# A change to a kernel

A Trainium2 kernel in raw Bass. Each change is traced through the code before it is run; then its result is given, and at the end why.

## The inputs

From the reference program:

~~~python
kernel_name = 'mk_gnn_resnorm_d1_gnn_r16_466f2a'
~~~

The reference program's inputs, by name, type and shape:

~~~text
x: float32 [3125, 128]
src: int32 [100000]
dst: int32 [100000]
edge_type_5: int32 [100000]
L0_gnn_W_Q: float32 [5, 8, 128, 16]
L0_gnn_W_K: float32 [5, 8, 128, 16]
L0_gnn_W_V: float32 [5, 8, 128, 16]
L0_gnn_attn_bias: float32 [5, 8]
L0_gnn_out_proj_w: float32 [128, 128]
L0_gnn_out_proj_b: float32 [128]
L0_gnn_ln_gamma: float32 [128]
L0_gnn_ln_beta: float32 [128]
~~~

## The kernel

This version passes the check below. Parts that the changes do not touch are left out, as marked.

~~~python
import concourse.bass as bass
from concourse import mybir
from contextlib import ExitStack
N = 3125
E = 100000
R = 5
H = 8
D = 16
C = 128
NB = 25
NQ = 196
HQ = 98
NT = 4 * NQ
KEYS = N * R
DUP_ROW = KEYS + 128
ROWS = 16128
QW = C + H
AW = C + H
NEG = -1.0e9
FAR = -1.0e30
EPS = 1e-5
SPAN = 24
SLOTS = 64
LC = H + 1
LAG = 23
KR = 26
OR = 25
PF = 3
SEEK = 500
POOL = 11264
TURNS = (2, 5, 8, 11, 14)
NORMS = (5, 6, 7, 13, 14)
FETCH = 2
F32 = mybir.dt.float32
BF16 = mybir.dt.bfloat16
I32 = mybir.dt.int32
U32 = mybir.dt.uint32
ALU = mybir.AluOpType
ACT = mybir.ActivationFunctionType
AX = mybir.AxisListType
def first_quad(b):
    return max(8 * b - 2, 0)
def last_quad(b):
    return min(8 * b + 9, NQ - 1)
def last_block(q):
    return min((16 * q + 58) // 128, NB - 1)
class Own:
    def __init__(self, sems, inc, per):
        self.sems = sems
        self.inc = inc
        self.per = per
    def wait(self, eng, turn):
        n = len(self.sems)
        if n == 1:
            eng.wait_ge(self.sems[0], (turn + 1) * (self.inc * self.per))
        else:
            eng.wait_ge(self.sems[turn % n], (turn // n + 1) * self.inc * self.per)
    def wait_all(self, eng, times):
        for t in range(max(times - len(self.sems), 0), times):
            self.wait(eng, t)
    def end(self, ins, i):
        sem = self.sems[0] if len(self.sems) == 1 else self.sems[i % len(self.sems)]
        for one in ins if isinstance(ins, list) else [ins]:
            one.then_inc(sem, self.inc)
class Counted:
    def __init__(self, sem, per):
        self.sem = sem
        self.per = per
        self.values = []
    def wait(self, eng, turn):
        eng.wait_ge(self.sem, self.values[turn])
    def wait_all(self, eng, times):
        self.wait(eng, times - 1)
    def end(self, ins, i):
        for one in ins if isinstance(ins, list) else [ins]:
            one.then_inc(self.sem, 1)
class Queues:
    def __init__(self, nc, ctx, parent=None):
        self.nc = nc
        self.ctx = ctx
        self.parent = parent
        self.steps = dict(parent.steps) if parent else {}
        names = ("scalar", "vector", "gpsimd", "tensor")
        self.tick = parent.tick if parent else ctx.enter_context(nc.semaphore("tick"))
        self.counts = parent.counts if parent else {k: ctx.enter_context(nc.semaphore("n_" + k)) for k in names}
        self.count = {}
        self.lists = {"sync": [], "scalar": [], "vector": [], "gpsimd": [], "tensor": []}
    def step(self, eng, name, inc, rolled):
        if name in self.steps:
            return
        inc, n, per = (*inc, 1)[:3] if isinstance(inc, tuple) else (inc, 1, 1)
        if inc == 1 and not rolled:
            self.steps[name] = Counted(self.counts[eng], per)
        else:
            self.steps[name] = Own([self.ctx.enter_context(self.nc.semaphore(f"s_{name}_{k}")) for k in range(n)],
                                   inc, per)
    def loop(self, count, body, rolled):
        for eng, name, inc, _, _ in body:
            self.step(eng, name, inc, rolled)
        for key in self.lists:
            mine = [b for b in body if b[0] == key]
            if not mine:
                continue
            if rolled:
                self.lists[key].append((None, mine, count))
            else:
                for i in range(count):
                    for _, name, inc, after, emit in mine:
                        fixed = [a if len(a) == 3 else (a[0], i + a[1]) for a in after]
                        self.lists[key].append((i, name, fixed, lambda e, i=i, emit=emit: emit(e, i)))
    def once(self, eng, name, inc, after, emit):
        self.step(eng, name, inc, False)
        self.lists[eng].append((-1, name, after, lambda e: emit(e, 0)))
    def at(self, eng, name, inc, turn, after, emit):
        self.step(eng, name, inc, False)
        self.lists[eng].append((turn, name, after, emit))
    def number(self):
        self.count = dict(self.parent.count) if self.parent else dict.fromkeys(self.lists, 0)
        for key, entries in self.lists.items():
            for turn, name, *_ in entries:
                if turn is not None and isinstance(self.steps[name], Counted):
                    one = self.steps[name]
                    self.count[key] += one.per
                    assert turn in (-1, len(one.values)), (name, turn, len(one.values))
                    one.values.append(self.count[key])
    def turn(self, eng, mine, i, key):
        for _, name, _, after, emit in mine:
            for a in after:
                if len(a) == 3:
                    self.steps[a[0]].wait_all(eng, a[2])
                elif a[1] == 0 or not isinstance(i, int) or i + a[1] >= 0:
                    self.steps[a[0]].wait(eng, i + a[1])
            if key == "gpsimd":
                eng.sem_inc(self.tick, 1)
            self.steps[name].end(emit(eng, i), i)
# ... lines 136 to 150 left out
class Region:
    def __init__(self, ap):
        self.ap = ap
        self.off = 0
    def take(self, shape, dt=F32, parts=128):
        n = 1
        for k in shape:
            n *= k
        words = n if dt not in (BF16,) else (n + 1) // 2
        a = self.ap[0:parts, self.off:self.off + words]
        self.off += words
        if dt != F32:
            a = a.bitcast(dt)
        names = "abcde"[:len(shape)]
        if len(shape) > 1:
            a = a.rearrange(f"p ({' '.join(names)}) -> p {' '.join(names)}",
                            **{m: k for m, k in zip(names, shape)})
        return a
def build(nc, x, src, dst, typ, wqs, wk, wv, bias, wo, bo, gamma, beta, out):
    ctx = ExitStack()
    with ctx:
        def sb(name, shape, dt=F32):
            return ctx.enter_context(nc.sbuf_tensor(name, shape, dt))
        def ps(name, shape, dt=F32):
            return ctx.enter_context(nc.psum_tensor(name, shape, dt))
        KV = nc.dram_tensor("KVtab", [NB * 640, 2 * C], F32).ap()
        QT = nc.dram_tensor("Qtab", [NB * 640, QW], F32).ap()
        QF = nc.dram_tensor("Qfast", [NB * 640, C], F32).ap()
        MX = nc.dram_tensor("MXtab", [ROWS, H], F32).ap()
        ACC = nc.dram_tensor("ACCtab", [ROWS, AW], F32).ap()
        CT = nc.dram_tensor("Ctab", [NB * 640, 48], BF16).ap()
        LB = [nc.dram_tensor(f"Ltab{b}", [(last_quad(b) - first_quad(b) + 1) * 512, LC], F32).ap() for b in range(NB)]
        ring = sb("ring", [128, KR * 4 * 2 * C])
        pool = sb("pool", [128, POOL])
        wq = sb("wq", [128, R, C])
        xs = sb("xs", [128, NB, C])
        aggT = sb("aggT", [128, NB * 128 + 32])
        hb = sb("hb", [128, 10, C])
        keyf = sb("keyf", [128, NT])
        kvi = sb("kvi", [128, NT], U32)
        relk = sb("relk", [128, NT], BF16)
# ... lines 192 to 196 left out
        beb = sb("beb", [128, C])
        ident = sb("ident", [128, 128])
        identb = sb("identb", [128, 128], BF16)
        pid = sb("pid", [128, 1])
        nk = sb("nk", [128, R, NB])
        io32 = sb("io32", [128, 32], BF16)
        strel = sb("strel", [128, NB], U32)
        n0i = sb("n0i", [1, NQ], I32)
        kbi = sb("kbi", [1, NQ], I32)
        flag = sb("flag", [1, 1], I32)
        pp = [ps(f"pp{i}", [128, 512]) for i in range(8)]
        early = Region(pool[:, :])
        xT = early.take([NB * 128])
        W = early.take([2, R, C])
        stg = early.take([2, R, 2 * C])
        stq = early.take([2, R, QW])
        assert early.off <= POOL
        temp = Region(ring[:, :])
        natd = temp.take([2, 577], I32, HQ)
        nats = temp.take([2, 512], I32, HQ)
        natt = temp.take([2, 512], I32, HQ)
        fd = temp.take([2, 577], F32, HQ)
        fs = temp.take([2, 512], F32, HQ)
        ft = temp.take([2, 512], F32, HQ)
        junk = natd.bitcast(F32)[:, :, 0:576]
        far5 = temp.take([2, 2], I32, 100)
        far5f = temp.take([2, 2], F32, 100)
        cmp1 = temp.take([NB + 1, 200])
        woS = temp.take([C])
        rows = temp.take([NB, SEEK], I32)
        rowsf = rows.bitcast(F32)
        nf = temp.take([NB])
        cnt = temp.take([NB])
        qi = temp.take([NB], U32)
        cnt2 = temp.take([NB])
        stf = temp.take([NB])
        n0f = temp.take([NQ])
        t4 = temp.take([NQ, 4])
        viol = temp.take([4], F32, HQ)
        v196 = temp.take([NQ])
        lim6 = temp.take([NQ])
        v25 = temp.take([2, NB])
        tot = temp.take([8])
        ones = temp.take([1])
        base = temp.take([NB])
        q = Queues(nc, ctx)
        once, loop = q.once, q.loop
        once("gpsimd", "id0", 1, [], lambda e, i: e.memset(ident[:, :], 0.0))
        once("gpsimd", "id", 1, [("id0", None, 1)], lambda e, i: e.affine_select(
            out=ident[:, :], in_=ident[:, :], compare_op=ALU.not_equal, fill=1.0, base=0,
            pattern=[[-1, 128]], channel_multiplier=1))
        once("gpsimd", "pid", 1, [], lambda e, i: e.iota(
# ... lines 249 to 259 left out
        for b in range(NB):
            end = edge
            while end < NQ and last_block(end) == b:
                end += 1
            if end > edge:
                once("gpsimd", "lim6", 1, [], lambda e, i, a=edge, z=end, b=b: e.memset(
                    lim6[:, a:z], float(128 * (b + 1) - 26)))
            edge = end
        once("vector", "nz", 1, [], lambda e, i: e.memset(natd[:, :, :], N))
        once("vector", "nz", 1, [], lambda e, i: e.memset(nats[:, 1, :], 0))
        once("vector", "nz", 1, [], lambda e, i: e.memset(natt[:, 1, :], 0))
        once("vector", "xz", 1, [], lambda e, i: e.memset(xs[:, 24, :], 0.0))
        for c in range(2):
            once("sync", "far", 16, [], lambda e, i, c=c: e.dma_start(
                far5[:, c, :], dst[c * 50000:(c + 1) * 50000].rearrange("(r c) -> r c", c=SEEK)[:, 0:2]))
        once("sync", "nat", 16, [("nz", None, 3)], lambda e, i: e.dma_start(
            natd[0:98, 0, 0:512], dst[0:HQ * 512].rearrange("(r c) -> r c", c=512)))
        once("sync", "nat", 16, [("nz", None, 3)], lambda e, i: e.dma_start(
            natd[0:98, 0, 512:577], dst[512:512 + HQ * 512].rearrange("(r c) -> r c", c=512)[:, 0:65]))
        once("sync", "nat", 16, [("nz", None, 3)], lambda e, i: e.dma_start(
            natd[0:97, 1, 0:512], dst[HQ * 512:195 * 512].rearrange("(r c) -> r c", c=512)))
        once("sync", "nat", 16, [("nz", None, 3)], lambda e, i: e.dma_start(
            natd[0:96, 1, 512:577], dst[99 * 512:195 * 512].rearrange("(r c) -> r c", c=512)[:, 0:65]))
        once("sync", "nat", 16, [("nz", None, 3)], lambda e, i: e.dma_start(
            natd[96:97, 1, 512:577], dst[195 * 512:195 * 512 + 65].rearrange("(r c) -> r c", r=1)))
        once("sync", "nat", 16, [("nz", None, 3)], lambda e, i: e.dma_start(
            natd[97:98, 1, 0:160], dst[195 * 512:E].rearrange("(r c) -> r c", r=1)))
        for t, a in ((nats, src), (natt, typ)):
            once("sync", "nst", 16, [], lambda e, i, t=t, a=a: e.dma_start(
                t[0:98, 0, :], a[0:HQ * 512].rearrange("(r c) -> r c", c=512)))
            once("sync", "nst", 16, [("nz", None, 3)], lambda e, i, t=t, a=a: e.dma_start(
                t[0:97, 1, :], a[HQ * 512:195 * 512].rearrange("(r c) -> r c", c=512)))
            once("sync", "nst", 16, [("nz", None, 3)], lambda e, i, t=t, a=a: e.dma_start(
                t[97:98, 1, 0:160], a[195 * 512:E].rearrange("(r c) -> r c", r=1)))
        once("scalar", "xl", 16, [], lambda e, i: e.dma_start(
            xs[:, 0:24, :], x[0:3072, :].rearrange("(b p) c -> p b c", p=128)))
        once("scalar", "xl", 16, [("xz", None, 1)], lambda e, i: e.dma_start(xs[0:53, 24, :], x[3072:N, :]))
        for k, a in ((0, wk), (1, wv), (2, wqs)):
            for r in range(R):
                once("scalar", "wl" if k < 2 else "wlq", 16, [], lambda e, i, k=k, a=a, r=r: e.dma_start(
                    (wq if k == 2 else W[:, k, :, :])[:, r, :].rearrange("p (k d) -> p k d", d=D), a[r].rearrange("k h d -> h k d")))
        once("scalar", "wlo", 16, [], lambda e, i: e.dma_start(woS[:, :], wo))
        once("scalar", "wlo", 16, [], lambda e, i: e.dma_start(
            bb[:, :, :].rearrange("p r h -> p (r h)"),
            bias.rearrange("r h -> (r h)").partition_broadcast(128)))
        for dst_, a in ((bob, bo), (gab, gamma), (beb, beta)):
            once("scalar", "wlo", 16, [], lambda e, i, d=dst_, a=a: e.dma_start(d[:, :], a.partition_broadcast(128)))
        once("vector", "f5", 1, [("far", None, 2)], lambda e, i: e.tensor_copy(far5f[:, :, :], far5[:, :, :]))
        once("vector", "idb", 1, [("id", None, 1)], lambda e, i: e.tensor_copy(identb[:, :], ident[:, :]))
        for c in range(2):
            once("tensor", "f5b", 1, [("f5", None, 1), ("id", None, 1)], lambda e, i, c=c: e.matmul(
                pp[6][:, c * 100:(c + 1) * 100], far5f[:, c, 0:1].broadcast_to([100, 128]), ident[0:100, 0:100],
                start=True, stop=True))
        once("vector", "cmp", 1, [("f5b", None, 2)], lambda e, i: e.tensor_copy(cmp1[:, 0, :], pp[6][:, 0:200]))
        for b in range(NB):
            once("vector", "cnt", 1, [("cmp", None, 1), ("nf", None, 1)], lambda e, i, b=b: e.tensor_scalar(
                cmp1[:, 1 + b, :], cmp1[:, 0, :], nf[:, b:b + 1], None, ALU.is_lt, op1=ALU.add,
                accum_out=cnt[:, b:b + 1]))
        once("vector", "cnt1", 1, [("cnt", None, NB)], lambda e, i: e.tensor_scalar(
            cnt[:, :], cnt[:, :], -1.0, 0.0, ALU.add, ALU.max))
        once("vector", "qi", 1, [("cnt1", None, 1)], lambda e, i: e.tensor_copy(qi[:, :], cnt[:, :]))
        for b in range(NB):
            once("gpsimd", "rows", (16, 1), [("qi", None, 1)], lambda e, i, b=b: e.indirect_dma_start(
                rows[:, b, :], None, dst.rearrange("(r c) -> r c", c=SEEK),
                bass.IndirectOffsetOnAxis(qi[:, b:b + 1], 0)))
        once("vector", "fd", 1, [("nat", None, 6)], lambda e, i: e.tensor_copy(fd[:, :, :], natd[:, :, :]))
        once("vector", "fs", 1, [("nst", None, 6)], lambda e, i: e.tensor_copy(fs[:, :, :], nats[:, :, :]))
        once("vector", "ft", 1, [("nst", None, 6)], lambda e, i: e.tensor_copy(ft[:, :, :], natt[:, :, :]))
        once("vector", "fkv", 1, [("fs", None, 1), ("ft", None, 1)], lambda e, i: e.scalar_tensor_tensor(
            fs[:, :, :], fs[:, :, :], 5.0, ft[:, :, :], ALU.mult, ALU.add))
        once("vector", "fk", 1, [("fkv", None, 1), ("fd", None, 1)], lambda e, i: e.scalar_tensor_tensor(
            ft[:, :, :], fd[:, :, 0:512], 5.0, ft[:, :, :], ALU.mult, ALU.add))
        def turn(name, plane, need, before):
            for c in range(2):
                for j in range(4):
                    once("tensor", name, 1, [(need, None, 1), ("id", None, 1)] + before,
                         lambda e, i, c=c, j=j: e.transpose(
                             pp[6 + c][:, j * HQ:(j + 1) * HQ], plane[:, c, j:512:4], ident[0:HQ, 0:HQ]))
        def turned(c):
            return pp[6 + c][:, 0:4 * HQ].rearrange("p (j r) -> p r j", j=4)
        def place(t, c):
            return t[:, c * 4 * HQ:(c + 1) * 4 * HQ].rearrange("p (r j) -> p r j", j=4)
        def first_nodes():
            for c in range(2):
                once("tensor", "tn0", 1, [("fd", None, 1), ("id", None, 1)], lambda e, i, c=c: e.matmul(
                    pp[7][:, c * HQ:(c + 1) * HQ], fd[:, c, 0:1].broadcast_to([HQ, 128]), ident[0:HQ, 0:HQ],
                    start=True, stop=True))
        once("vector", "n0f", 1, [("tn0", None, 2)], lambda e, i: e.tensor_copy(n0f[:, :], pp[7][:, 0:NQ]))
        once("vector", "n0i", 1, [("n0f", None, 1)], lambda e, i: e.tensor_copy(n0i[:, :], n0f[0:1, :]))
        once("vector", "kbi", 1, [("n0f", None, 1)], lambda e, i: e.tensor_scalar(
            kbi[:, :], n0f[0:1, :], 5.0, None, ALU.mult))
        once("vector", "v1", 1, [("fd", None, 1)], lambda e, i: e.scalar_tensor_tensor(
            junk[:, :, :], fd[:, :, 1:577], 1.0, fd[:, :, 0:576], ALU.mult, ALU.is_lt, accum_out=viol[:, 0:1]))
# ... lines 353 to 372 left out
        once("vector", "relk", 1, [("pad", None, 1), ("t4", None, 1)], lambda e, i: e.tensor_tensor(
            relk[:, :], cmp1.rearrange("p a b -> p (a b)")[:, 0:NT], t4.rearrange("p a b -> p (a b)"), ALU.add))
        def violations():
            once("tensor", "vt", 1, [("v1", None, 1), ("v2", None, 1), ("v3r", None, 1), ("ones", None, 1),
                                     ("keyf", None, 2)],
                 lambda e, i: e.matmul(pp[7][0:1, 256:260], ones[0:HQ, :], viol[:, :], start=True, stop=True))
        once("vector", "tot", 1, [("vt", None, 1)], lambda e, i: e.tensor_copy(tot[0:1, 0:4], pp[7][0:1, 256:260]))
# ... lines 380 to 389 left out
        once("vector", "stf", 1, [("seek", None, NB), ("cnt1", None, 1)], lambda e, i: e.scalar_tensor_tensor(
            stf[:, :], cnt[:, :], float(SEEK), cnt2[:, :], ALU.mult, ALU.add))
        once("vector", "v4", 1, [("stf", None, 1), ("base", None, 1)], lambda e, i: e.tensor_tensor(
            v25[:, 0, :], stf[:, :], base[:, :], ALU.subtract))
# ... lines 394 to 402 left out
        once("vector", "totr", 1, [("v5r", None, 1), ("v6r", None, 1), ("tot1", None, 1)], lambda e, i: e.tensor_reduce(
            tot[0:1, 6:7], tot[0:1, 0:6], AX.X, ALU.add))
        once("vector", "flag", 1, [("totr", None, 1)], lambda e, i: e.tensor_scalar(
            flag[:, :], tot[0:1, 6:7], 0.0, None, ALU.is_gt))
        def lift(e, b, out_, w, r0, r1):
            return e.matmul(out_, xT[:, b * 128:(b + 1) * 128],
                            w[:, r0:r1, :].rearrange("p r c -> p (r c)"), start=True, stop=True)
        def parts(ap):
            return ap.rearrange("p (r c) -> p r c", c=C)
        def turn_x(b):
            at("tensor", "xt", 1, b, [("xl", None, 2), ("id", None, 1), ("xtc", b - 1)],
               lambda e: e.transpose(pp[5][:, 0:128], xs[:, b, :], ident[:, :]))
            at("scalar", "xtc", 1, b, [("xt", b)], lambda e: e.activation(
                xT[:, b * 128:(b + 1) * 128], pp[5][:, 0:128], ACT.Copy))
        at = q.at
        once("tensor", "wg", 1, [("id", None, 1)],
             lambda e, i: e.transpose(pp[5][:, 0:128], ident[:, :], ident[:, :]))
        q.lists["tensor"].insert(0, q.lists["tensor"].pop())
        first_nodes()
        turn_x(0)
        for b in range(NB):
            if b + 1 < NB:
                turn_x(b + 1)
            at("tensor", "pa", 1, b, [("xtc", b), ("wl", None, 10), ("pk0", b - 2)],
               lambda e, b=b: lift(e, b, pp[b % 2][:, :], W[:, 0, :, :], 0, 4))
            at("scalar", "pk0", 1, b, [("pa", b), ("tabk", b - 2)], lambda e, b=b: e.activation(
                stg[:, b % 2, 0:4, 0:C], parts(pp[b % 2][:, :]), ACT.Copy))
            at("tensor", "pb", 1, b, [("pk1", b - 2)], lambda e, b=b: lift(e, b, pp[2 + b % 2][:, :], W[:, 1, :, :], 0, 4))
            at("scalar", "pk1", 1, b, [("pb", b), ("tabk", b - 2)], lambda e, b=b: e.activation(
                stg[:, b % 2, 0:4, C:2 * C], parts(pp[2 + b % 2][:, :]), ACT.Copy))
            at("tensor", "pc", 1, b, [("pk2", b - 1)], lambda e, b=b: [
                lift(e, b, pp[4][:, 0:C], W[:, 0, :, :], 4, 5), lift(e, b, pp[4][:, C:2 * C], W[:, 1, :, :], 4, 5)][1])
            at("scalar", "pk2", 1, b, [("pc", b), ("tabk", b - 2)], lambda e, b=b: e.activation(
                stg[:, b % 2, 4, :], pp[4][:, 0:2 * C], ACT.Copy))
            at("sync", "tabk", (16, 2), b, [("pk0", b), ("pk1", b), ("pk2", b)], lambda e, b=b: e.dma_start(
                KV[b * 640:(b + 1) * 640, :].rearrange("(p r) c -> p (r c)", r=R),
                stg[:, b % 2, :, :].rearrange("p r c -> p (r c)")))
            if b == TURNS[0]:
                turn("tn", fd, "fd", [("cmp", None, 1), ("n0f", None, 1)])
            elif b == TURNS[1]:
                turn("tv", fs, "fkv", [("reln", None, 2)])
            elif b == TURNS[2]:
                turn("tk", ft, "fk", [("kvi", None, 2)])
            elif b == TURNS[3]:
                violations()
            elif b == TURNS[4]:
                once("tensor", "pfree", 1, [("wlo", None, 5), ("tot", None, 1)],
                     lambda e, i: e.transpose(pp[7][:, 0:128], woS[:, :], ident[:, :]))
        once("vector", "woT", 1, [("pfree", None, 1)], lambda e, i: e.tensor_copy(woT[:, :], pp[7][:, 0:128]))
        slow = Queues(nc, ctx, q)
        for s in range(2):
            slow.once("vector", "stb", 1, [("wlo", None, 5)],
                      lambda e, i, s=s: e.tensor_copy(stq[:, s, :, C:QW], bb[:, :, :]))
        slow.loop(NB, [
            ("tensor", "pd", 1, [("wlq", None, 5), ("pk0", None, NB), ("pk1", None, NB), ("pk2", None, NB), ("pq0", -2)],
             lambda e, b: lift(e, b, pp[b % 2][:, :], wq, 0, 4)),
            ("scalar", "pq0", 1, [("pd", 0), ("tabq", -2)], lambda e, b: e.activation(
                stq[:, b % 2, 0:4, 0:C], parts(pp[b % 2][:, :]), ACT.Copy, scale=0.25)),
            ("tensor", "pe", 1, [("pq1", -2)], lambda e, b: lift(e, b, pp[2 + b % 2][:, 0:C], wq, 4, 5)),
            ("vector", "pq1", 1, [("pe", 0), ("tabq", -2)], lambda e, b: e.tensor_scalar(
                stq[:, b % 2, 4, 0:C], pp[2 + b % 2][:, 0:C], 0.25, None, ALU.mult)),
            ("sync", "tabq", (16, 2), [("pq0", 0), ("pq1", 0), ("stb", None, 2)], lambda e, b: e.dma_start(
                QT[b * 640:(b + 1) * 640, :].rearrange("(p r) c -> p (r c)", r=R),
                stq[:, b % 2, :, :].rearrange("p r c -> p (r c)"))),
# ... lines 467 to 474 left out
        def run(key, e):
# ... lines 476 to 486 left out
            with e.Else():
                quick.emit(key, e)
                if key == "sync":
                    for name, n in quick.ends:
                        quick.steps[name].wait_all(e, n)
            if key == "sync":
                q.steps["tabk"].wait_all(e, NB)
        @block.sync
        def _(e):
            run("sync", e)
        @block.scalar
        def _(e):
            run("scalar", e)
        @block.vector
        def _(e):
            run("vector", e)
        @block.gpsimd
        def _(e):
            run("gpsimd", e)
        @block.tensor
        def _(e):
            run("tensor", e)
def general(q, pp, v):
    once, loop = q.once, q.loop
    KV, QT, MX, ACC = v["KV"], v["QT"], v["MX"], v["ACC"]
    keyf, kvi, ident, pid, aggT = (v[k] for k in ("keyf", "kvi", "ident", "pid", "aggT"))
    room = Region(v["ring"][:, :])
    def sb(name, shape, dt=F32):
        return room.take(shape[1:], dt)
# ... lines 516 to 533 left out
    L = sb("g_L", [128, NT * H])
# ... lines 535 to 542 left out
    X = sb("g_X", [128, H, 128])
    mx = sb("g_mx", [128, H])
    ex = sb("g_ex", [128, H])
    EV = sb("g_EV", [128, AW])
    up = sb("g_up", [128, AW])
    KR, LB0, LB1, TT = pp[0][:, 0:128], pp[1], pp[2], pp[3][:, 0:AW]
    at = bass.ds
    def gather(buf, tab, idx):
        return lambda e, i: e.indirect_dma_start(buf[:, :], None, tab, bass.IndirectOffsetOnAxis(idx[:, 0:1], 0))
    def scatter(buf, tab, idx):
        return lambda e, i: e.indirect_dma_start(tab, bass.IndirectOffsetOnAxis(idx[:, 0:1], 0), buf[:, :], None)
    def row_of(col):
        return lambda e, i: e.matmul(KR, col[:, 0:1].broadcast_to([128, 128]), ident[:, :], start=True, stop=True)
    def spread(e, i):
        for h in range(H):
            last = e.matmul((LB0, LB1)[h // 4][:, (h % 4) * 128:(h % 4 + 1) * 128],
                            lg[:, h:h + 1].broadcast_to([128, 128]), ident[:, :], start=True, stop=True)
        return last
# ... lines 561 to 666 left out
def finish(q, pp, v):
    loop = q.loop
    xs, aggT, woT, bob, gab, beb, out = (v[k] for k in ("xs", "aggT", "woT", "bob", "gab", "beb", "out"))
# ... lines 670 to 676 left out
    q.once("vector", "feps", 1, [], lambda e, i: e.memset(epst[:, :], EPS))
    def stats(p, src, before):
        return [
            ("vector", f"{p}bs", 1, before, lambda e, b: e.bn_stats(st[:, b % 2, :], src(b))),
            ("vector", f"{p}ba", 1, [(f"{p}bs", 0)], lambda e, b: e.bn_aggr(mv[:, b % 2, :], st[:, b % 2, :])),
            ("scalar", f"{p}sq", 1, [(f"{p}ba", 0), ("feps", None, 1)], lambda e, b: e.activation(
                sd[:, b % 2:b % 2 + 1], mv[:, b % 2, 1:2], ACT.Sqrt, bias=epst[:, 0:1])),
            ("vector", f"{p}rc", 1, [(f"{p}sq", 0)], lambda e, b: e.reciprocal(
                sd[:, b % 2:b % 2 + 1], sd[:, b % 2:b % 2 + 1])),
            ("vector", f"{p}nm", 1, [(f"{p}rc", 0)], lambda e, b: e.tensor_scalar(
                src(b), src(b), mv[:, b % 2, 0:1], sd[:, b % 2:b % 2 + 1], ALU.subtract, ALU.mult)),
        ]
# ... lines 689 to 705 left out
def fast(q, pp, v):
    q.ends = []
    at = q.at
    ring, xs, aggT, hb, keyf, kvi, relk, reln = (
        v[k] for k in ("ring", "xs", "aggT", "hb", "keyf", "kvi", "relk", "reln"))
    woT, bb, bob, gab, beb, identb, nk, io32, strel, n0i, kbi = (
        v[k] for k in ("woT", "bb", "bob", "gab", "beb", "identb", "nk", "io32", "strel", "n0i", "kbi"))
    wq, ident = v["wq"], v["ident"]
    pid, KV, QF, CT, LB, out = (v[k] for k in ("pid", "KV", "QF", "CT", "LB", "out"))
# ... lines 715 to 719 left out
    X = room.take([2, H, SLOTS])
# ... lines 721 to 729 left out
    LR = sb("LR", [128, KR, 4, LC])
# ... lines 731 to 747 left out
    at("vector", "npid", 1, 0, [("pid", None, 1)], lambda e: e.tensor_scalar(
        npid[:, :], pid[:, :], -1.0, None, ALU.mult))
    at("vector", "one", 1, 0, [], lambda e: e.memset(one[:, :], 1.0))
    at("vector", "onesr", 1, 0, [], lambda e: e.memset(onesr[:, :], 1.0))
# ... lines 752 to 754 left out
    def values(e, key, table, what, k):
        if k % 8 == 0 or (key, what) not in regs:
            base = k - k % 8
            n = min(8, NQ - base)
            if (key, what) not in regs:
                regs[key, what] = [e.alloc_register(f"{what}{m}") for m in range(8)]
            e.load(regs[key, what][:n], table[0:1, base:base + n])
        top = (N - 1) * (5 if table is kbi else 1)
        return e.snap(regs[key, what][k % 8], min_val=0, max_val=top)
    def gathers(k):
        def emit(e):
            return [e.indirect_dma_start(
                kv[:, k % KR, j, :], None, KV, bass.IndirectOffsetOnAxis(kvi[:, 4 * k + j:4 * k + j + 1], 0))
                for j in range(4)]
        at("gpsimd", "kv", (16, 6, 4), k, [("tabk", None, NB), ("woT", None, 1), ("av", k - KR), ("prod", k - KR), ("kv", k - 6)]
           , emit)
    def spread(k):
        def emit(e):
            for j in range(4):
                last = e.matmul(pp[0][:, j * C:(j + 1) * C],
                                relk[:, 4 * k + j:4 * k + j + 1].broadcast_to([128, 128]), identb[:, :],
                                start=True, stop=True)
            return last
        at("tensor", "bc", 1, k, [("relk", None, 1), ("idb", None, 1), ("pk0", None, NB), ("abs", k - 1)], emit)
        at("scalar", "abs", 1, k, [("bc", k), ("npid", 0), ("oh2", k - 2), ("tabk", None, NB)],
           lambda e: e.activation(ab[:, k % 2, :], pp[0][:, :], ACT.Abs, bias=npid[:, 0:1]))
        at("scalar", "oh1", 1, k, [("abs", k), ("one", 0), ("qe", k - 2)],
           lambda e: e.activation(ohf[:, k % 2, :], ab[:, k % 2, :], ACT.Relu, bias=one[:, 0:1], scale=-1.0))
        at("scalar", "oh2", 1, k, [("abs", k), ("ce", k - OR)],
           lambda e: e.activation(ohr[:, k % OR, :], ab[:, k % 2, :], ACT.Relu, bias=one[:, 0:1], scale=-1.0))
    def load_q(k):
        at("sync", "qw", (16, 3), k, [("tq", None, last_block(k) + 1), ("kbi", None, 1), ("qe", k - 3)],
           lambda e: e.dma_start(qwin[:, k % 3, :], QF[bass.ds(values(e, "sync", kbi, "kq", k), 128), :]))
    def make_q(b, part):
        if part == 0:
            at("tensor", "xq", 1, b, [("pk1", None, NB), ("qd", b - 1)],
               lambda e: e.transpose(pp[1][:, 0:C], xs[:, b, :], ident[:, :]))
            at("scalar", "xqc", 1, b, [("xq", b), ("qc", b - 1), ("tabk", None, NB)],
               lambda e: e.activation(xqT[:, :], pp[1][:, 0:C], ACT.Copy))
        elif part == 1:
            at("tensor", "qa", 1, b, [("xqc", b), ("wlq", None, 5)], lambda e: e.matmul(
                pp[1][:, :], xqT[:, :], wq[:, 0:4, :].rearrange("p r c -> p (r c)"), start=True, stop=True))
            at("scalar", "qb", 1, b, [("qa", b), ("tq", b - 1)], lambda e: e.activation(
                stq[:, 0:4, :], pp[1][:, :].rearrange("p (r c) -> p r c", c=C), ACT.Copy, scale=0.25))
        else:
            at("tensor", "qc", 1, b, [("qb", b)], lambda e: e.matmul(
                pp[1][:, 0:C], xqT[:, :], wq[:, 4, :], start=True, stop=True))
            at("scalar", "qd", 1, b, [("qc", b), ("tq", b - 1)], lambda e: e.activation(
                stq[:, 4, :], pp[1][:, 0:C], ACT.Copy, scale=0.25))
            at("sync", "tq", (16, 2), b, [("qd", b)], lambda e: e.dma_start(
                QF[b * 640:(b + 1) * 640, :].rearrange("(p r) c -> p (r c)", r=R),
                stq[:, :, :].rearrange("p r c -> p (r c)")))
    def queries(k):
        def emit(e):
            for j in range(4):
                last = e.matmul(pp[2 + k % 2][:, j * C:(j + 1) * C], ohf[:, k % 2, j * C:(j + 1) * C],
                                qwin[:, k % 3, :], start=True, stop=True)
            return last
        at("tensor", "qe", 1, k, [("oh1", k), ("qw", k), ("prod", k - 2)], emit)
    def holders(k):
        return [b for b in range(NB) if first_quad(b) <= k <= last_quad(b)]
    written = {}
    def logits(k, part):
        used = [(f"lb{b}", None, last_quad(b) - first_quad(b) + 1) for b in holders(k - KR)] if k >= KR else []
        if part == 0:
            at("vector", "prod", 1, k, [("qe", k), ("kv", k), ("red", k - 1)], lambda e: e.tensor_tensor(
                prod[:, :].rearrange("p (j c) -> p j c", j=4), pp[2 + k % 2][:, :].rearrange("p (j c) -> p j c", j=4),
                kv[:, k % KR, :, 0:C], ALU.mult))
        elif part == 1:
            at("vector", "red", 1, k, [("prod", k), ("ta", k - KR)] + used, lambda e: e.tensor_reduce(
                LR[:, k % KR, :, 0:H], prod[:, :].rearrange("p (j h d) -> p j h d", j=4, d=D), AX.X, ALU.add))
        elif part == 2:
            at("vector", "kc", 1, k, [("keyf", None, 2)] + used, lambda e: e.tensor_copy(
                LR[:, k % KR, :, H], keyf[:, 4 * k:4 * k + 4]))
        else:
            for b in holders(k):
                t = written.get(b, 0)
                written[b] = t + 1
                f = (k - first_quad(b)) * 512
                at("sync", f"lb{b}", 16, t, [("red", k), ("kc", k)], lambda e, b=b, f=f: e.dma_start(
                    LB[b][f:f + 512, :].rearrange("(p j) c -> p (j c)", j=4),
                    LR[:, k % KR, :, :].rearrange("p j c -> p (j c)")))
    def fetch(b):
        n = last_quad(b) - first_quad(b) + 1
        at("gpsimd", "sg", (16, 2), b, [(f"lb{b}", None, n), ("xa", R * b - 1)],
           lambda e: e.indirect_dma_start(lwin[:, :], None, LB[b], bass.IndirectOffsetOnAxis(strel[:, b:b + 1], 0)))
    def maxima(t, part):
        b, r = divmod(t, R)
        win = lwin.rearrange("p (j c) -> p c j", c=LC)
# ... lines 844 to 862 left out
    def exps(t):
        b, r = divmod(t, R)
        def emit(e):
            return [e.activation(X[:, t % 2, h, :], X[:, t % 2, h, :], ACT.Exp, bias=c16[:, r, h:h + 1],
                                 accum_out=sm[:, r, h:h + 1]) for h in range(H)]
        at("scalar", "ex", (1, 1, H), t, [("mu", t), ("ra", b - 1)], emit)
# ... lines 869 to 882 left out
    def load_c(k):
        n = last_block(k) + 1
        at("sync", "cl", (16, 3), k, [("cw", None, n), ("kbi", None, 1), ("ce", k - 3)],
           lambda e: e.dma_start(cwin[:, k % 3, :], CT[bass.ds(values(e, "sync", kbi, "kc", k), 128), :]))
    def bring(k):
        def emit(e):
            for j in range(4):
                for m in range(3):
                    last = e.matmul(pp[4 + k % 2][:, j * 16:(j + 1) * 16], ohr[:, k % OR, j * C:(j + 1) * C],
                                    cwin[:, k % 3, m * 16:(m + 1) * 16], start=(m == 0), stop=(m == 2))
            return last
        at("tensor", "ce", 1, k, [("oh2", k), ("cl", k), ("atn", k - 2)], emit)
    def consts_of(k, lo):
        return pp[4 + k % 2][:, 0:64].rearrange("p (j c) -> p j c", j=4)[:, :, lo:lo + H]
    def shift(k):
        at("vector", "ta", 1, k, [("ce", k), ("te", k - 2), ("red", k)], lambda e: e.tensor_tensor(
            tt[:, k % 2, :, :], LR[:, k % KR, :, 0:H], consts_of(k, 0), ALU.add))
        at("scalar", "te", 1, k, [("ta", k), ("atn", k - 2)], lambda e: e.activation(
            te[:, k % 2, :, :], tt[:, k % 2, :, :], ACT.Exp))
    def weigh(k, part):
        if part == 0:
            at("vector", "on", 1, k, [("reln", None, 2), ("io32", None, 1), ("ag", k - 2)], lambda e: e.tensor_tensor(
# ... lines 905 to 914 left out
    def collect(k):
        def emit(e):
            for j in range(4):
                last = e.matmul(pp[6 + k % 2][:, 0:32], av[:, k % 2, j * C:(j + 1) * C], ohn[:, k % 2, j, :],
                                start=(j == 0), stop=(j == 3))
            return last
        at("tensor", "ag", 1, k, [("av", k), ("on", k), ("aa", k - 2)]
           + [("h0", b) for b in range(NB) if last_quad(b) + 1 == k - 2], emit)
    def gather_in(k):
        def emit(e):
            to = aggT[:, bass.ds(values(e, "vector", n0i, "na", k), 32)]
            return e.tensor_tensor(to, to, pp[6 + k % 2][:, 0:32], ALU.add)
        at("vector", "aa", 1, k, [("ag", k), ("az", 0), ("aa", k - 1), ("n0i", None, 1)], emit)
    def project(b):
        P = pp[6 + (last_quad(b) + 1) % 2][:, 128:256]
        m = b % 10
        def emit(e):
            e.matmul(P, aggT[:, b * 128:(b + 1) * 128], woT[:, :], start=True, stop=False)
            return e.matmul(P, onesr[0:1, :], bob[0:1, :], start=False, stop=True)
        at("tensor", "fo", 1, b, [("aa", min(last_quad(b) + 1, NQ - 1)), ("woT", None, 1), ("h0", b - 1),
                                  ("onesr", 0)], emit)
        at("vector", "h0", 1, b, [("fo", b)] + ([("n2", b - 10), ("od", b // 5 - 2)] if b >= 10 else []),
           lambda e: e.tensor_tensor(hb[:, m, :], P, xs[:, b, :], ALU.add))
    def project_stats(b):
        m = b % 10
        at("vector", "b1", 1, b, [("h0", b)], lambda e: e.bn_stats(st[:, 0, :], hb[:, m, :]))
        at("vector", "b2", 1, b, [("b1", b)], lambda e: e.bn_aggr(mv[:, 0, m, :], st[:, 0, :]))
    def root(g, n):
        m = g % 2 * 5
        at("scalar", f"q{n}", 1, g, [(f"b{2 * n}", 5 * g + 4), ("eps", 0)], lambda e: e.activation(
            sd[:, n - 1, m:m + 5], mv[:, n - 1, m:m + 5, 1], ACT.Sqrt, bias=epst[:, 0:1]))
        at("vector", f"r{n}", 1, g, [(f"q{n}", g)], lambda e: e.reciprocal(sd[:, n - 1, m:m + 5], sd[:, n - 1, m:m + 5]))
    def norm1(b, part):
        g, m = b // 5, b % 10
        y = hb[:, m, :]
        if part == 0:
            at("vector", "n1", 1, b, [("r1", g)], lambda e: e.scalar_tensor_tensor(
                y, y, mv[:, 0, m, 0:1], gab[:, :], ALU.subtract, ALU.mult))
        elif part == 1:
            at("vector", "g1", 1, b, [("n1", b)], lambda e: e.scalar_tensor_tensor(
                y, y, sd[:, 0, m:m + 1], xs[:, b, :], ALU.mult, ALU.add))
        elif part == 2:
            at("vector", "g2", 1, b, [("g1", b)], lambda e: e.tensor_tensor(y, y, beb[:, :], ALU.add))
        elif part == 3:
            at("vector", "b3", 1, b, [("g2", b)], lambda e: e.bn_stats(st[:, 1, :], y))
        else:
            at("vector", "b4", 1, b, [("b3", b)], lambda e: e.bn_aggr(mv[:, 1, m, :], st[:, 1, :]))
    def norm2(g):
        for m in range(5):
            k = g % 2 * 5 + m
            at("vector", "n2", 1, 5 * g + m, [("r2", g)], lambda e, k=k: e.tensor_scalar(
                hb[:, k, :], hb[:, k, :], mv[:, 1, k, 0:1], sd[:, 1, k:k + 1], ALU.subtract, ALU.mult))
        k = g % 2 * 5
        if g < 4:
            at("sync", "od", 16, g, [("n2", 5 * g + 4)], lambda e: e.dma_start(
                out[640 * g:640 * (g + 1), :].rearrange("(b p) c -> p b c", p=128), hb[:, k:k + 5, :]))
        else:
            at("sync", "od", 16, 4, [("n2", 24)], lambda e: e.dma_start(
                out[2560:3072, :].rearrange("(b p) c -> p b c", p=128), hb[:, 0:4, :]))
            at("sync", "od", 16, 5, [("n2", 24)], lambda e: e.dma_start(out[3072:N, :], hb[0:53, 4, :]))
    for b in range(2):
        for part in range(3):
            make_q(b, part)
    for k in range(PF):
        gathers(k)
        load_q(k)
    spread(0)
    spread(1)
    queries(0)
    S = NQ + LAG + 22
    first, begin = {}, 0
    for t in range(R * NB):
        begin = max(begin, last_quad(t // R) + 2 + t % R)
        first[begin] = t
        begin += 2 if t % R == R - 1 else 1
    second = {s + 1: t for s, t in first.items()}
    whole = {s + 2: t // R for s, t in first.items() if t % R == R - 1}
    done = {max(last_quad(b) + LAG + 3, 8 * b + LAG + 12): b for b in range(NB)}
    last = {s: b // 5 for s, b in done.items() if b % 5 == 4}
    norms = {}
    for s, g in last.items():
        for m in range(5):
            norms[s + (NORMS if g < 4 else (3, 4, 5, 6, 7))[m]] = 5 * g + m
    after = {s + (NORMS[4] + 2 if g < 4 else 9): g for s, g in last.items()}
    for s in range(S):
        c = s - LAG
# ... lines 1001 to 1003 left out
        for b in range(NB):
            if min(last_quad(b) + FETCH, NQ - 1) == s + PF:
                fetch(b)
        if s + PF < NQ:
# ... lines 1008 to 1058 left out
        if s in done:
            project(done[s])
        if s - 1 in done:
            project_stats(done[s - 1])
        if s in whole:
            constants(whole[s])
        if s in after:
            root(after[s], 2)
            norm2(after[s])
    q.ends = [(f"lb{b}", last_quad(b) - first_quad(b) + 1) for b in range(NB)] + [("cw", NB), ("tq", NB), ("od", 6)]
_INS = ["x", "src", "dst", "edge_type_5", "L0_gnn_W_Q", "L0_gnn_W_K", "L0_gnn_W_V", "L0_gnn_attn_bias",
        "L0_gnn_out_proj_w", "L0_gnn_out_proj_b", "L0_gnn_ln_gamma", "L0_gnn_ln_beta"]
def kernel(**inputs):
    import numpy as np
    import concourse.bacc as bacc
    from concourse.bass_utils import run_bass_kernel_spmd
    nc = bacc.Bacc("TRN2", target_bir_lowering=False, num_devices=1)
    arrays, args = {}, []
    for name in _INS:
        a = np.ascontiguousarray(inputs[name])
        arrays["in_" + name] = a
        args.append(nc.dram_tensor("in_" + name, a.shape, mybir.dt.from_np(a.dtype), kind="ExternalInput").ap())
    args.append(nc.dram_tensor("out_0", (N, C), F32, kind="ExternalOutput").ap())
    build(nc, *args)
    r = run_bass_kernel_spmd(nc, [arrays], core_ids=[0])
    return r.results[0]["out_0"]
~~~

## The check

Each version is built for the chip and then run in the instruction-level simulator with its race detector on. The run must end, and the outputs must be finite and agree with the reference within bounds. A version can fail by a data race, a semaphore race, a deadlock, NaN or inf, wrong values, a read of memory that it has not written, or a refusal by the build. The simulator fills memory that was never written with NaN and refuses most reads of bytes that still belong to an earlier tile.

## Change 1, to the kernel above

~~~diff
--- before.py
+++ after.py
@@ -26,9 +26,9 @@
 KR = 26
 OR = 25
 PF = 3
-SEEK = 500
+SEEK = 250
 POOL = 11264
-TURNS = (2, 5, 8, 11, 14)
+TURNS = (3, 6, 9, 13, 16, 18, 20)
 NORMS = (5, 6, 7, 13, 14)
 FETCH = 2
 F32 = mybir.dt.float32
@@ -210,6 +210,7 @@
         W = early.take([2, R, C])
         stg = early.take([2, R, 2 * C])
         stq = early.take([2, R, QW])
+        eqs = early.take([R, C])
         assert early.off <= POOL
         temp = Region(ring[:, :])
         natd = temp.take([2, 577], I32, HQ)
@@ -219,9 +220,9 @@
         fs = temp.take([2, 512], F32, HQ)
         ft = temp.take([2, 512], F32, HQ)
         junk = natd.bitcast(F32)[:, :, 0:576]
-        far5 = temp.take([2, 2], I32, 100)
-        far5f = temp.take([2, 2], F32, 100)
-        cmp1 = temp.take([NB + 1, 200])
+        far5 = temp.take([4, 2], I32, 100)
+        far5f = temp.take([4, 2], F32, 100)
+        cmp1 = temp.take([NB + 1, 400])
         woS = temp.take([C])
         rows = temp.take([NB, SEEK], I32)
         rowsf = rows.bitcast(F32)
@@ -269,9 +270,8 @@
         once("vector", "nz", 1, [], lambda e, i: e.memset(nats[:, 1, :], 0))
         once("vector", "nz", 1, [], lambda e, i: e.memset(natt[:, 1, :], 0))
         once("vector", "xz", 1, [], lambda e, i: e.memset(xs[:, 24, :], 0.0))
-        for c in range(2):
-            once("sync", "far", 16, [], lambda e, i, c=c: e.dma_start(
-                far5[:, c, :], dst[c * 50000:(c + 1) * 50000].rearrange("(r c) -> r c", c=SEEK)[:, 0:2]))
+        once("sync", "far", 16, [], lambda e, i: e.dma_start(
+            far5[:, :, :], dst.rearrange("(c r s) -> r c s", c=4, s=SEEK)[:, :, 0:2]))
         once("sync", "nat", 16, [("nz", None, 3)], lambda e, i: e.dma_start(
             natd[0:98, 0, 0:512], dst[0:HQ * 512].rearrange("(r c) -> r c", c=512)))
         once("sync", "nat", 16, [("nz", None, 3)], lambda e, i: e.dma_start(
@@ -295,22 +295,22 @@
             xs[:, 0:24, :], x[0:3072, :].rearrange("(b p) c -> p b c", p=128)))
         once("scalar", "xl", 16, [("xz", None, 1)], lambda e, i: e.dma_start(xs[0:53, 24, :], x[3072:N, :]))
         for k, a in ((0, wk), (1, wv), (2, wqs)):
-            for r in range(R):
-                once("scalar", "wl" if k < 2 else "wlq", 16, [], lambda e, i, k=k, a=a, r=r: e.dma_start(
-                    (wq if k == 2 else W[:, k, :, :])[:, r, :].rearrange("p (k d) -> p k d", d=D), a[r].rearrange("k h d -> h k d")))
+            once("scalar", "wl" if k < 2 else "wlq", 16, [], lambda e, i, k=k, a=a: e.dma_start(
+                (wq if k == 2 else W[:, k, :, :]).rearrange("p r (k d) -> p (r k) d", d=D),
+                a.rearrange("r k h d -> h (r k) d")))
         once("scalar", "wlo", 16, [], lambda e, i: e.dma_start(woS[:, :], wo))
         once("scalar", "wlo", 16, [], lambda e, i: e.dma_start(
             bb[:, :, :].rearrange("p r h -> p (r h)"),
             bias.rearrange("r h -> (r h)").partition_broadcast(128)))
         for dst_, a in ((bob, bo), (gab, gamma), (beb, beta)):
             once("scalar", "wlo", 16, [], lambda e, i, d=dst_, a=a: e.dma_start(d[:, :], a.partition_broadcast(128)))
-        once("vector", "f5", 1, [("far", None, 2)], lambda e, i: e.tensor_copy(far5f[:, :, :], far5[:, :, :]))
+        once("vector", "f5", 1, [("far", None, 1)], lambda e, i: e.tensor_copy(far5f[:, :, :], far5[:, :, :]))
         once("vector", "idb", 1, [("id", None, 1)], lambda e, i: e.tensor_copy(identb[:, :], ident[:, :]))
-        for c in range(2):
+        for c in range(4):
             once("tensor", "f5b", 1, [("f5", None, 1), ("id", None, 1)], lambda e, i, c=c: e.matmul(
                 pp[6][:, c * 100:(c + 1) * 100], far5f[:, c, 0:1].broadcast_to([100, 128]), ident[0:100, 0:100],
                 start=True, stop=True))
-        once("vector", "cmp", 1, [("f5b", None, 2)], lambda e, i: e.tensor_copy(cmp1[:, 0, :], pp[6][:, 0:200]))
+        once("vector", "cmp", 1, [("f5b", None, 4)], lambda e, i: e.tensor_copy(cmp1[:, 0, :], pp[6][:, 0:400]))
         for b in range(NB):
             once("vector", "cnt", 1, [("cmp", None, 1), ("nf", None, 1)], lambda e, i, b=b: e.tensor_scalar(
                 cmp1[:, 1 + b, :], cmp1[:, 0, :], nf[:, b:b + 1], None, ALU.is_lt, op1=ALU.add,
@@ -409,31 +409,47 @@
                             w[:, r0:r1, :].rearrange("p r c -> p (r c)"), start=True, stop=True)
         def parts(ap):
             return ap.rearrange("p (r c) -> p r c", c=C)
-        def turn_x(b):
-            at("tensor", "xt", 1, b, [("xl", None, 2), ("id", None, 1), ("xtc", b - 1)],
-               lambda e: e.transpose(pp[5][:, 0:128], xs[:, b, :], ident[:, :]))
-            at("scalar", "xtc", 1, b, [("xt", b)], lambda e: e.activation(
-                xT[:, b * 128:(b + 1) * 128], pp[5][:, 0:128], ACT.Copy))
         at = q.at
+        def turn_x(b, before):
+            P = pp[4 + b % 2][:, 256:384]
+            at("tensor", "xt", 1, b, [("xl", None, 2), ("id", None, 1), ("pk2", b - 4), ("xtc", b - 2)],
+               lambda e: e.transpose(P, xs[:, b, :], ident[:, :]))
+            return lambda: at("scalar", "xtc", 1, b, [("xt", b)] + before, lambda e: e.activation(
+                xT[:, b * 128:(b + 1) * 128], P, ACT.Copy))
+        def early_q(b):
+            P = pp[6]
+            at("tensor", "ea", 1, b, [("wlq", None, 1), ("keyf", None, 2), ("eb", b - 1)],
+               lambda e: lift(e, b, P[:, :], wq, 0, 4))
+            at("vector", "eq0", 1, b, [("ea", b), ("tp", b - 1)], lambda e: e.tensor_scalar(
+                eqs[:, 0:4, :], parts(P[:, :]), 0.25, None, ALU.mult))
+            at("tensor", "ec", 1, b, [("eq0", b)], lambda e: lift(e, b, P[:, 0:C], wq, 4, 5))
+            at("vector", "eb", 1, b, [("ec", b), ("tp", b - 1)], lambda e: e.tensor_scalar(
+                eqs[:, 4, :], P[:, 0:C], 0.25, None, ALU.mult))
+            at("sync", "tp", (16, 2), b, [("eb", b)], lambda e: e.dma_start(
+                QF[b * 640:(b + 1) * 640, :].rearrange("(p r) c -> p (r c)", r=R),
+                eqs.rearrange("p r c -> p (r c)")))
         once("tensor", "wg", 1, [("id", None, 1)],
              lambda e, i: e.transpose(pp[5][:, 0:128], ident[:, :], ident[:, :]))
         q.lists["tensor"].insert(0, q.lists["tensor"].pop())
         first_nodes()
-        turn_x(0)
+        turn_x(0, [])()
+        turn_x(1, [])()
         for b in range(NB):
-            if b + 1 < NB:
-                turn_x(b + 1)
-            at("tensor", "pa", 1, b, [("xtc", b), ("wl", None, 10), ("pk0", b - 2)],
+            at("tensor", "pa", 1, b, [("xtc", b), ("wl", None, 2), ("pk0", b - 2)],
                lambda e, b=b: lift(e, b, pp[b % 2][:, :], W[:, 0, :, :], 0, 4))
             at("scalar", "pk0", 1, b, [("pa", b), ("tabk", b - 2)], lambda e, b=b: e.activation(
                 stg[:, b % 2, 0:4, 0:C], parts(pp[b % 2][:, :]), ACT.Copy))
             at("tensor", "pb", 1, b, [("pk1", b - 2)], lambda e, b=b: lift(e, b, pp[2 + b % 2][:, :], W[:, 1, :, :], 0, 4))
             at("scalar", "pk1", 1, b, [("pb", b), ("tabk", b - 2)], lambda e, b=b: e.activation(
                 stg[:, b % 2, 0:4, C:2 * C], parts(pp[2 + b % 2][:, :]), ACT.Copy))
-            at("tensor", "pc", 1, b, [("pk2", b - 1)], lambda e, b=b: [
-                lift(e, b, pp[4][:, 0:C], W[:, 0, :, :], 4, 5), lift(e, b, pp[4][:, C:2 * C], W[:, 1, :, :], 4, 5)][1])
+            turned_x = turn_x(b + 2, [("pc", b)]) if b + 2 < NB else None
+            at("tensor", "pc", 1, b, [("pk2", b - 2), ("xtc", b)], lambda e, b=b: [
+                lift(e, b, pp[4 + b % 2][:, 0:C], W[:, 0, :, :], 4, 5),
+                lift(e, b, pp[4 + b % 2][:, C:2 * C], W[:, 1, :, :], 4, 5)][1])
             at("scalar", "pk2", 1, b, [("pc", b), ("tabk", b - 2)], lambda e, b=b: e.activation(
-                stg[:, b % 2, 4, :], pp[4][:, 0:2 * C], ACT.Copy))
+                stg[:, b % 2, 4, :], pp[4 + b % 2][:, 0:2 * C], ACT.Copy))
+            if turned_x:
+                turned_x()
             at("sync", "tabk", (16, 2), b, [("pk0", b), ("pk1", b), ("pk2", b)], lambda e, b=b: e.dma_start(
                 KV[b * 640:(b + 1) * 640, :].rearrange("(p r) c -> p (r c)", r=R),
                 stg[:, b % 2, :, :].rearrange("p r c -> p (r c)")))
@@ -445,6 +461,8 @@
                 turn("tk", ft, "fk", [("kvi", None, 2)])
             elif b == TURNS[3]:
                 violations()
+            elif b in TURNS[5:]:
+                early_q(TURNS.index(b) - 5)
             elif b == TURNS[4]:
                 once("tensor", "pfree", 1, [("wlo", None, 5), ("tot", None, 1)],
                      lambda e, i: e.transpose(pp[7][:, 0:128], woS[:, :], ident[:, :]))
@@ -454,7 +472,7 @@
             slow.once("vector", "stb", 1, [("wlo", None, 5)],
                       lambda e, i, s=s: e.tensor_copy(stq[:, s, :, C:QW], bb[:, :, :]))
         slow.loop(NB, [
-            ("tensor", "pd", 1, [("wlq", None, 5), ("pk0", None, NB), ("pk1", None, NB), ("pk2", None, NB), ("pq0", -2)],
+            ("tensor", "pd", 1, [("wlq", None, 1), ("pk0", None, NB), ("pk1", None, NB), ("pk2", None, NB), ("pq0", -2)],
              lambda e, b: lift(e, b, pp[b % 2][:, :], wq, 0, 4)),
             ("scalar", "pq0", 1, [("pd", 0), ("tabq", -2)], lambda e, b: e.activation(
                 stq[:, b % 2, 0:4, 0:C], parts(pp[b % 2][:, :]), ACT.Copy, scale=0.25)),
@@ -783,25 +801,26 @@
         at("scalar", "oh2", 1, k, [("abs", k), ("ce", k - OR)],
            lambda e: e.activation(ohr[:, k % OR, :], ab[:, k % 2, :], ACT.Relu, bias=one[:, 0:1], scale=-1.0))
     def load_q(k):
-        at("sync", "qw", (16, 3), k, [("tq", None, last_block(k) + 1), ("kbi", None, 1), ("qe", k - 3)],
+        at("sync", "qw", (16, 3), k, [("tp", None, 2), ("tq", max(last_block(k) - 2, -1)), ("kbi", None, 1), ("qe", k - 3)],
            lambda e: e.dma_start(qwin[:, k % 3, :], QF[bass.ds(values(e, "sync", kbi, "kq", k), 128), :]))
     def make_q(b, part):
+        n = b - 2
         if part == 0:
-            at("tensor", "xq", 1, b, [("pk1", None, NB), ("qd", b - 1)],
+            at("tensor", "xq", 1, n, [("pk1", None, NB), ("qd", n - 1)],
                lambda e: e.transpose(pp[1][:, 0:C], xs[:, b, :], ident[:, :]))
-            at("scalar", "xqc", 1, b, [("xq", b), ("qc", b - 1), ("tabk", None, NB)],
+            at("scalar", "xqc", 1, n, [("xq", n), ("qc", n - 1), ("tabk", None, NB)],
                lambda e: e.activation(xqT[:, :], pp[1][:, 0:C], ACT.Copy))
         elif part == 1:
-            at("tensor", "qa", 1, b, [("xqc", b), ("wlq", None, 5)], lambda e: e.matmul(
+            at("tensor", "qa", 1, n, [("xqc", n), ("wlq", None, 5)], lambda e: e.matmul(
                 pp[1][:, :], xqT[:, :], wq[:, 0:4, :].rearrange("p r c -> p (r c)"), start=True, stop=True))
-            at("scalar", "qb", 1, b, [("qa", b), ("tq", b - 1)], lambda e: e.activation(
+            at("scalar", "qb", 1, n, [("qa", n), ("tq", n - 1)], lambda e: e.activation(
                 stq[:, 0:4, :], pp[1][:, :].rearrange("p (r c) -> p r c", c=C), ACT.Copy, scale=0.25))
         else:
-            at("tensor", "qc", 1, b, [("qb", b)], lambda e: e.matmul(
+            at("tensor", "qc", 1, n, [("qb", n)], lambda e: e.matmul(
                 pp[1][:, 0:C], xqT[:, :], wq[:, 4, :], start=True, stop=True))
-            at("scalar", "qd", 1, b, [("qc", b), ("tq", b - 1)], lambda e: e.activation(
+            at("scalar", "qd", 1, n, [("qc", n), ("tq", n - 1)], lambda e: e.activation(
                 stq[:, 4, :], pp[1][:, 0:C], ACT.Copy, scale=0.25))
-            at("sync", "tq", (16, 2), b, [("qd", b)], lambda e: e.dma_start(
+            at("sync", "tq", (16, 2), n, [("qd", n)], lambda e: e.dma_start(
                 QF[b * 640:(b + 1) * 640, :].rearrange("(p r) c -> p (r c)", r=R),
                 stq[:, :, :].rearrange("p r c -> p (r c)")))
     def queries(k):
@@ -972,9 +991,6 @@
             at("sync", "od", 16, 4, [("n2", 24)], lambda e: e.dma_start(
                 out[2560:3072, :].rearrange("(b p) c -> p b c", p=128), hb[:, 0:4, :]))
             at("sync", "od", 16, 5, [("n2", 24)], lambda e: e.dma_start(out[3072:N, :], hb[0:53, 4, :]))
-    for b in range(2):
-        for part in range(3):
-            make_q(b, part)
     for k in range(PF):
         gathers(k)
         load_q(k)
@@ -1065,7 +1081,7 @@
         if s in after:
             root(after[s], 2)
             norm2(after[s])
-    q.ends = [(f"lb{b}", last_quad(b) - first_quad(b) + 1) for b in range(NB)] + [("cw", NB), ("tq", NB), ("od", 6)]
+    q.ends = [(f"lb{b}", last_quad(b) - first_quad(b) + 1) for b in range(NB)] + [("cw", NB), ("tq", NB - 2), ("tp", 2), ("od", 6)]
 _INS = ["x", "src", "dst", "edge_type_5", "L0_gnn_W_Q", "L0_gnn_W_K", "L0_gnn_W_V", "L0_gnn_attn_bias",
         "L0_gnn_out_proj_w", "L0_gnn_out_proj_b", "L0_gnn_ln_gamma", "L0_gnn_ln_beta"]
 def kernel(**inputs):
~~~

### Trace

1. Diff in order.
- Constants: SEEK 250; TURNS has seven entries.
- `eqs` [5,128] in `early` (pool).
- `far5`, `far5f` become [4,2]; `cmp1` becomes [26,400]; `rows` shrinks with SEEK.
- One `far` DMA replaces two; `f5` waits for 1.
- Weights: one DMA per k, so `wl` has 2 entries and `wlq` has 1.
- Four `f5b` matmuls go into pp[6][0:400]; `cmp` waits for 4.
- `turn_x` uses pp[4 + b%2][256:384]; `pc` and `pk2` alternate pp[4] and pp[5].
- `early_q` is new: pp[6], `eqs`, semaphore pair `tp`, QF blocks 0 and 1.
- `pa` waits `wl` 2; slow `pd` waits `wlq` 1.
- `load_q` waits `tp` 2 and a shifted `tq`; `make_q` turns are n = b-2.
- The prologue `make_q(0..1)` is gone; `ends` is adjusted.

2. Space. `early`: 3200 + 1280 + 2560 + 1360 + 640 = 9040 words, under POOL 11264. In `ring` (26*4*2*128 = 26624 words), the six edge planes take 6404, `cmp1` 26*400 = 10400 and `rows` 25*250 = 6250. That is 23054 before the smaller items. `cmp1` grew by 5200 while `rows` shrank by 6250, so the region total falls.

3. `far` DMA. `dst.rearrange("(c r s) -> r c s", c=4, s=250)` gives r = 100, and element (r,c,0) is dst[c*25000 + 250r]. The tile is [100,4,2], so shapes agree. `IndirectOffsetOnAxis` uses rows of 250, and 400 firsts are counted by `cnt`, so the highest index is 399 of 400 rows. The matmul output 4*100 = 400 columns fits one bank, and `("f5b", None, 4)` matches four entries.

4. Weight DMA. Source `r k h d -> h (r k) d`: the r stride is H times the k stride, so (r k) merges. The destination `p r (k d) -> p (r k) d` is contiguous for W[:, k] and for `wq`. Runs are 16 fp32 values; 128*40 = 5120 runs over 16 engines is 320 each, far below the 65,535 descriptors per engine that the Trainium skill's page "DMA: Bandwidth & Descriptors" gives as the limit.

5. `turn_x` and `pc`, first trips. Tensor order: wg, tn0, xt0 (pp[4]), xt1 (pp[5]), pa0, pb0, xt2 (pp[4]), pc0 (pp[4]). xt2 waits xtc0; pc0 waits xtc0. Scalar order: xtc0, xtc1, pk0, pk1, pk2(0), xtc2, with xtc2 waiting `("pc", 0)`. Could scalar read pp[4] while tensor writes it? At b = 10, xt12 waits pk2(8) and xtc10, the last readers of pp[4], and xtc12 waits pc10, the last writer. pc12 then waits pk2(10) and xtc12. At b = 24 `turned_x` is None. Neither a collision nor a cycle appears.

6. `early_q`. b = 18 gives TURNS.index 5, turn 0; b = 20 gives turn 1. ea0 waits `keyf`, eq0 waits ea0, ec0 waits eq0, eb0 waits ec0, tp0 waits eb0. ea1 waits eb0, and eq0(1) waits `("tp", 0)`, protecting the single `eqs`. `tp` turns 0 and 1 use separate semaphores, each reaching 16. `ea` waits `("wlq", None, 1)`, that is 16, which the single DMA supplies. The vector entries stand before `woT`, whose producer `pfree` is at b = 16 on tensor, earlier than ea0, so no cycle comes from that order.

7. Does anything in `fast` overwrite `eqs` before tp1 has read it? The scalar writes in `spread` are gated by `("tabk", None, NB)`. The deciding pool layout and the body of `run` are partly left out, so whether bytes overlap cannot be settled from the print. It stays an open possibility.

8. `load_q`: block 2 needs tq turn 0, block 24 needs turn 22 = `last_block - 2`. `("tp", None, 2)` covers blocks 0 and 1. Only the latest `tq` is waited on, but `("tq", n - 1)` in `qb` and `qd` chains the earlier ones. With NB - 2 = 23 turns, `ends` matches.

9. Every reader of the altered counts needs checking. `wl`: `pa` has 2. `wlq`: `ea` has 1, `pd` has 1. But in `make_q`, part 1, the new line reads `at("tensor", "qa", 1, n, [("xqc", n), ("wlq", None, 5)], ...)`. The count is still 5.

10. Value of that wait. `once("scalar", "wlq", 16, ...)` makes an `Own` with one semaphore, inc 16, per 1. `wait_all(eng, 5)` runs t from max(5-1, 0) = 4 to 4, and `wait` issues `wait_ge(sems[0], (4 + 1) * 16)`, i.e. at least 80. Who increments it? The loop over k now has one entry with k = 2, giving 16 in total. `Queues(nc, ctx, q)` copies `steps`, so `fast` uses this same object if built the same way as `slow`; no printed line re-declares `wlq`. Could `emit` (left out) drop the wait as already met? Tensor has waited only for 16 in `ea`, and 80 is higher, so no sound elision covers it.

11. Is `qa` reached? The prologue calls are removed, but `ends` waits `("tq", NB - 2)` and `load_q` for block 2 waits tq turn 0, so `make_q(2, 1)` must be issued from the loop (partly left out). It sits in the `fast` lists, entered when the flag says the sorted-edge assumptions hold. Tensor stops at qa turn 0, before its matmul; `qb`, `qc`, `qd`, tq0 never follow, then `qw` for the first quad with last_block 2 stalls sync, and later `qe` never runs. If the flag chose the slow path, `pd` with 1 would pass, but no changed line found here raises a violation.

12. Weighing. The wait for 80 on a semaphore ending at 16 is certain on every schedule of the fast path. The overlap question of step 7 is only possible and depends on unseen lines. No shape, space or operand fault was found that would stop the build. The forecast is a hang on tensor at the first `qa`.

Verdict before the run: it deadlocks (chance of passing: 3 in 100).

### Result

The version deadlocked.

~~~text
DeadlockException: Deadlock detected!
simulate(): machine quiescent with 10 timeline(s) still parked — deadlock:
  The program has branches, so an instruction said to be still to come may never run.
  Core 0: PE is stuck at I-28254 (Matmult, kernel.py:814): s_wlq_0 (Sem110) is 16 and must be >= 80. Everything found on this core that adds to it has run; ACT I-5935 (DMACopy, kernel.py:298) is the last in program order.
  Core 0: PL is stuck at I-23857 (RegisterMove, just before kernel.py:859): s_lb0_0 (Sem174) is 48 and must be >= 160. SP I-463 (DMACopy, kernel.py:853) would add 16, but comes 2 instructions after I-460, where SP is stuck; 6 more instructions would add to it.
  Core 0: ACT is stuck at I-6538 (Activation, kernel.py:816): n_tensor (Sem104) is 147 and must be >= 148. PE I-28254 (Matmult, kernel.py:814) would add 1, but PE is stuck at it; 867 more instructions would add to it.
  Core 0: DVE is stuck at I-13083 (EventSemaphore, just before kernel.py:839): n_tensor (Sem104) is 147 and must be >= 150. PE I-28254 (Matmult, kernel.py:814) would add 1, but PE is stuck at it; 867 more instructions would add to it.
  Core 0: SP is stuck at I-460 (DMACopy, kernel.py:823): n_scalar (Sem101) is 116 and must be >= 121. ACT I-6538 (Activation, kernel.py:816) would add 1, but ACT is stuck at it; 1846 more instructions would add to it.
~~~

## Trying a fix

Steps 9 and 10 found it: PE is stuck at the `qa` Matmult (kernel.py:814), where `s_wlq_0` is 16 and must be >= 80. ACT I-5935 was its last increment. The stale count 5 in `make_q` has to become 1; the printed `ea` and `pd` already use 1.

~~~diff
--- before.py
+++ after.py
@@ -812,5 +812,5 @@
                lambda e: e.activation(xqT[:, :], pp[1][:, 0:C], ACT.Copy))
         elif part == 1:
-            at("tensor", "qa", 1, n, [("xqc", n), ("wlq", None, 5)], lambda e: e.matmul(
+            at("tensor", "qa", 1, n, [("xqc", n), ("wlq", None, 1)], lambda e: e.matmul(
                 pp[1][:, :], xqT[:, :], wq[:, 0:4, :].rearrange("p r c -> p (r c)"), start=True, stop=True))
             at("scalar", "qb", 1, n, [("qa", n), ("tq", n - 1)], lambda e: e.activation(
~~~

With count 1 the wait asks for 16, which the single weight DMA supplies, so `qa`, `qb`, `qc`, `qd` and `tq` can follow and release `qw`. The patch adds no instruction and no space. The risk left is a second fault hidden behind the hang: a later write of `fast` into the bytes of `eqs`, or a `make_q` placed too late in left-out lines. The block-to-turn mapping is consistent, so a pass is likely. Chance of passing: 88 in 100.

The patched version passed the check.

The run confirms that the stale count was the fault: with `("wlq", None, 1)` the check passes; the patched version was not run on a chip. The patch cures the fault, adds no order, and keeps every part of the change. The printed code shows no other wait on `wlq` that still asks for 5. The pass does not show how the left-out layout places the buffers of `fast` relative to `eqs`.

## Why change 1 failed

The rule that decides is count times increment, from `Own.wait_all` and `wait`: a wait may ask for no more than the entries under its name post. Before the change the five per-`r` DMAs posted the full 80, so the count 5 was right.

The Trainium skill's DMA page says that the full 16 means all data has landed, so `wq` is loaded before `qa` reads it. A chip running the unrepaired fast path would hang too, since nothing could raise the semaphore further; not run.

The trace in hindsight. The forecast was right, and steps 9 and 10 decided it.

Step 5 is false in "Tensor order: wg, tn0, xt0": four `f5b` matmuls are entered before `first_nodes()`, so they stand between `wg` and `tn0`. The bank argument is unaffected.

Step 11 is false in "then `qw` for the first quad with last_block 2 stalls sync". SP is stuck at kernel.py:823, the `tq` DMA of `make_q`, which waits for `qd`.

Step 7 rested on left-out layout. The patched version keeps `eqs`, and the simulator found no race there. Step 10's doubt about `emit` and step 11's about the fast path are settled by the PE line.

To carry over. When several DMAs under one semaphore name are merged into one, recount every wait on that name, including those in other functions and in lines rewritten for another reason.
